# A change to a kernel

A Trainium2 kernel in Tile for eight cores. Each change is traced through the code before it is run; then its result is given, and at the end why.

## The inputs

From the reference program:

~~~python
kernel_name = 'mk_adaln_d1_jaxref_r4_0fc955'
~~~

The reference program's inputs, by name, type and shape, before any split over the cores:

~~~text
L0_attn_x: bfloat16 [2, 2048, 256]
L0_attn_ln_w: bfloat16 [256]
L0_attn_ln_b: bfloat16 [256]
L0_attn_f_W_in: bfloat16 [1024, 256]
L0_attn_f_W_conv: bfloat16 [512, 4]
L0_attn_f_b_conv: bfloat16 [512]
L0_attn_f_W_x: bfloat16 [48, 512]
L0_attn_f_W_dt: bfloat16 [512, 16]
L0_attn_f_b_dt: bfloat16 [512]
L0_attn_f_A_log: bfloat16 [512, 16]
L0_attn_f_D: bfloat16 [512]
L0_attn_f_W_out: bfloat16 [256, 512]
L0_attn_b_W_in: bfloat16 [1024, 256]
L0_attn_b_W_conv: bfloat16 [512, 4]
L0_attn_b_b_conv: bfloat16 [512]
L0_attn_b_W_x: bfloat16 [48, 512]
L0_attn_b_W_dt: bfloat16 [512, 16]
L0_attn_b_b_dt: bfloat16 [512]
L0_attn_b_A_log: bfloat16 [512, 16]
L0_attn_b_D: bfloat16 [512]
L0_attn_b_W_out: bfloat16 [256, 512]
L0_ffn_gate_w: bfloat16 [8, 256]
L0_ffn_w1: bfloat16 [8, 256, 256]
L0_ffn_b1: bfloat16 [8, 256]
L0_ffn_w2: bfloat16 [8, 256, 256]
L0_ffn_b2: bfloat16 [8, 256]
L0_ffn_w3: bfloat16 [8, 256, 256]
L0_ffn_b3: bfloat16 [8, 256]
L0_ffn_sw1: bfloat16 [512, 256]
L0_ffn_sw2: bfloat16 [512, 256]
L0_ffn_sw3: bfloat16 [256, 512]
L0_c: bfloat16 [2, 256]
L0_wmod: bfloat16 [256, 1536]
~~~

## The kernel

This version passes the check below. Parts that the changes do not touch are left out, as marked.

~~~python
import contextlib
import numpy as np
import concourse.bass as bass
import concourse.tile as tile
from concourse import mybir
F32 = mybir.dt.float32
BF16 = mybir.dt.bfloat16
AF = mybir.ActivationFunctionType
ALU = mybir.AluOpType
T, D, DI, NS, R = 2048, 256, 512, 8, 16
CH = 512
NCH = T // CH
# ... lines 13 to 15 left out
def _core_tables():
    eye = np.eye(128, dtype=np.float32)
# ... lines 18 to 28 left out
def kernel(tc, ins, outs):
# ... lines 30 to 33 left out
    G = lambda n: ins["L0_ffn_" + n]
# ... lines 35 to 41 left out
    eye_rev = np.concatenate([np.eye(128, dtype=np.float32), np.eye(128, dtype=np.float32)[::-1]], axis=1)
    cst = nc.inline_tensor(np.ascontiguousarray(eye_rev), name="eye_rev")
    ET = mybir.EngineType
    with contextlib.ExitStack() as es:
        cp = es.enter_context(tc.tile_pool(name="const", bufs=1))
        wk = es.enter_context(tc.tile_pool(name="work", bufs=2, reuse_waits="tile"))
        dp = es.enter_context(tc.tile_pool(name="dram", bufs=2, space=bass.MemoryType.DRAM))
        pm = es.enter_context(tc.tile_pool(name="pm", bufs=4, space=bass.MemoryType.PSUM))
        pb = es.enter_context(tc.tile_pool(name="pb", bufs=3, space=bass.MemoryType.PSUM))
        py = es.enter_context(tc.tile_pool(name="py", bufs=1, space=bass.MemoryType.PSUM))
        es.enter_context(tc.manual_schedule(engines={ET.PE, ET.Activation, ET.DVE, ET.Pool, ET.SP}))
        pro = tc.tile_pool(name="pro", bufs=1)
        pp = pro.__enter__()
        wide = [False]
        cnt = [0]
        def mm():
            if wide[0]:
                cnt[0] += 1
                if cnt[0] % 2:
                    return pb.tile([128, 512], F32, name="pd", tag="pd")
            return pm.tile([128, 512], F32, name="mm", tag="mm")
        xts = {}
        def load_x(c):
            xt = xts[c] = wk.tile([128, 4, 256], BF16, name="xt")
            for j in range(4):
                i = c * 4 + j
# ... lines 68 to 79 stand in the diff
        nc.scalar.dma_start(out=wmod[:, :, 0:512], in_=wm_in[:, :, 0:512])
        NV = 4 + 1 + 1 + 1 + NS
        vv, win, wxp, wdt, wou = {}, {}, {}, {}, {}
        r = lambda ap: ap.rearrange("(k p) f -> p k f", p=128)
        r1 = lambda ap: ap.rearrange("(k p o) -> p k o", p=128, o=1)
        for d in "fb":
            vv[d] = pp.tile([128, 4, NV], BF16, name="vec_" + d)
            win[d] = pp.tile([128, 8, 256], BF16, name="win_" + d)
            nc.scalar.dma_start(out=vv[d][:, :, 0:4], in_=r(P(d, "W_conv")[:, :]))
            nc.sync.dma_start(out=win[d][:, 0:4, :], in_=P(d, "W_in")[0:512, :].rearrange("(k p) f -> p k f", p=128))
        lnw = pp.tile([128, 2, 2], BF16, name="lnw")
        for i, n in enumerate(("ln_w", "ln_b")):
            nc.gpsimd.dma_start(out=lnw[:, :, i:i + 1], in_=ins["L0_attn_" + n][:].rearrange("(k p o) -> p k o", p=128, o=1))
        for d in "fb":
            t = vv[d]
            nc.gpsimd.dma_start(out=t[:, :, 4:5], in_=r1(P(d, "b_conv")[:]))
            wxp[d] = pp.tile([32, 512], BF16, name="wxp_" + d)
# ... lines 97 to 99 left out
        for d in "fb":
            t = vv[d]
            wdt[d] = pp.tile([128, 4, 16], BF16, name="wdt_" + d)
            nc.gpsimd.dma_start(out=wdt[d][:], in_=P(d, "W_dt")[:, :].rearrange("(k p) f -> p k f", p=128))
            nc.sync.dma_start(out=t[:, :, 5:6], in_=r1(P(d, "b_dt")[:]))
            nc.sync.dma_start(out=t[:, :, 6:7], in_=r1(P(d, "D")[:]))
            nc.sync.dma_start(out=t[:, :, 7:7 + NS], in_=r(P(d, "A_log")[:, bass.ds(nh * NS, NS)]))
            wou[d] = pp.tile([128, 2, 512], BF16, name="wou_" + d)
        nc.sync.dma_start(out=wmod[:, :, 512:1536], in_=wm_in[:, :, 512:1536])
        for d in "fb":
            nc.sync.dma_start(out=win[d][:, 4:8, :], in_=P(d, "W_in")[512:1024, :].rearrange("(k p) f -> p k f", p=128))
# ... lines 111 to 123 stand in the diff
            for _ in range(n):
                nc.tensor.matmul(warm[:], ones[:, 0:128], ones[:], start=True, stop=True)
        warm_pe(12)
        nc.gpsimd.memset(mhalf[:], -0.5)
        nc.gpsimd.affine_select(eye, ones[:, 0:128], pattern=[[1, 128]], compare_op=ALU.is_equal, fill=0.0, base=0, channel_multiplier=-1)
        nc.gpsimd.affine_select(rev, ones[:, 0:128], pattern=[[1, 128]], compare_op=ALU.is_equal, fill=0.0, base=-127, channel_multiplier=1)
        cS = cp.tile([128, 2, 3], BF16, name="cS")
        nc.scalar.activation(cS[:], cT[:], AF.Silu)
        ps = mm()
        for k in range(2):
            nc.tensor.matmul(ps[:], cS[:, k, 2:3].to_broadcast([128, 128]), wmod[:, k, 0:512], start=(k == 0), stop=(k == 1))
        sa_o = cp.tile([128, 256], F32, name="sa_o")
        ca_o = cp.tile([128, 256], F32, name="ca_o")
        nc.scalar.activation(ca_o[:], ps[:, 256:512], AF.Identity, bias=1.0)
        nc.scalar.copy(sa_o[:], ps[:, 0:256])
        def ln_stats(src, n, tagp):
            st = wk.tile([128, n, 6], F32, name="st", tag="st" + tagp)
            mv = wk.tile([128, n, 2], F32, name="mv", tag="mv" + tagp)
            for j in range(n):
                nc.vector.bn_stats(st[:, j, :], src[:, j, :])
                nc.vector.bn_aggr(mv[:, j, :], st[:, j, :])
            ve = wk.tile([128, n], F32, name="ve", tag="ve" + tagp)
            rs = wk.tile([128, n], F32, name="rs", tag="rs" + tagp)
            nc.gpsimd.tensor_scalar(ve[:], mv[:, :, 1], EPS, None, op0=ALU.add)
            nc.gpsimd.tensor_tensor(rs[:], ve[:], mhalf[:, 0:n], op=ALU.pow)
            return mv, rs
        def ln_norm(dst, src, mv, rs, n, act=False):
            if act:
                nb = wk.tile([128, n], F32, name="nb")
                nc.gpsimd.tensor_tensor(nb[:], mv[:, :, 0], rs[:], op=ALU.mult)
                nc.gpsimd.tensor_scalar(nb[:], nb[:], -1.0, None, op0=ALU.mult)
                yield
                yield
                for j in range(n):
                    nc.scalar.activation(dst[:, j, :], src[:, j, :], AF.Identity, scale=rs[:, j:j + 1], bias=nb[:, j:j + 1])
                return
            for j in range(n):
                nc.vector.tensor_scalar(dst[:, j, :], src[:, j, :], mv[:, j, 0:1], rs[:, j:j + 1], op0=ALU.subtract, op1=ALU.mult)
        def bc4(t, n):
            return t[:].unsqueeze(1).to_broadcast([128, n, 256])
# ... lines 164 to 200 left out
        def prep_rest():
            nc.vector.tensor_scalar(vec[:, :, 4:NV], vv["f"][:, :, 4:NV], m0, None, op0=ALU.mult)
            nc.vector.scalar_tensor_tensor(vec[:, :, 4:NV], vv["b"][:, :, 4:NV], m1, vec[:, :, 4:NV], op0=ALU.mult, op1=ALU.add)
            ps = mm()
            for k in range(4):
                for s, d in enumerate("fb"):
                    nc.tensor.matmul(ps[:, k * 32:(k + 1) * 32], wxp[d][:, k * 128:(k + 1) * 128], (S0, S1)[s][0:32, 0:32], start=(s == 0), stop=(s == 1))
# ... lines 208 to 210 left out
            ps = mm()
            for k in range(4):
                for s, d in enumerate("fb"):
                    nc.tensor.matmul(ps[0:16, k * 128:(k + 1) * 128], wdt[d][:, k, :], (S0, S1)[s], start=(s == 0), stop=(s == 1))
            nc.gpsimd.memset(wdT[:], 0.0)
            nc.vector.tensor_copy(wdT[0:16, :], ps[0:16, :])
        def prep_z():
            for i in range(2):
                ps = mm()
                for k in range(4):
                    for s, d in enumerate("fb"):
                        nc.tensor.matmul(ps[:, k * 128:(k + 1) * 128], win[d][:, 4 + k, i * 128:(i + 1) * 128], (S0, S1)[s], start=(s == 0), stop=(s == 1))
                nc.scalar.copy(wzT[:, i, :], ps[:])
                yield
        def prep_out():
            Dh = cp.tile([128, 4, 1], F32, name="Dh")
            nc.gpsimd.tensor_scalar(Dh[:], vec[:, :, 6:7], h0, None, op0=ALU.mult)
            for k in range(4):
                nc.gpsimd.tensor_scalar(dD[:, k, :], eye, Dh[:, k, :], None, op0=ALU.mult)
        def prep_wo():
            for k in range(4):
                ps = mm()
                for i in range(2):
                    for s, d in enumerate("fb"):
                        nc.tensor.matmul(ps[:, i * 128:(i + 1) * 128], wou[d][:, i, k * 128:(k + 1) * 128], (S0, S1)[s], start=(s == 0), stop=(s == 1))
                nc.scalar.copy(woT[:, k, :], ps[:, 0:256])
                yield
        xnTs, fr = {}, {}
# ... lines 239 to 245 stand in the diff
                nc.gpsimd.memset(xnT[:, :, 0:3], 0.0)
            else:
# ... lines 248 to 262 stand in the diff
            yield from ln_norm(hn, h_, mv, rs, 4, act=c > 0)
            yield
            for k in range(2):
                ps = mm()
                for j in range(4):
                    nc.tensor.matmul(ps[:, j * 128:(j + 1) * 128], hn[:, j, k * 128:(k + 1) * 128], perm, start=True, stop=True)
                nc.scalar.activation(xnT[:, k, 3:3 + CH], ps[:], AF.Identity, scale=lnwf[:, k, 0:1], bias=lnwf[:, k, 1:2])
                yield
        def front(c):
            f = fr[c] = {}
            xnT = xnTs[c]
            xc = f["xc"] = wk.tile([128, 4, CH], BF16, name="xc")
            sz = f["sz"] = wk.tile([128, 4, CH], BF16, name="sz")
            dt = f["dt"] = wk.tile([128, 4, CH], BF16, name="dt")
            dtu = wk.tile([128, 4, CH], BF16, name="dtu", bufs=1)
            uT = f["uT"] = wk.tile([128, 4, 512], BF16, name="uT")
            Cb = f["Cb"] = wk.tile([128, 8, CH], BF16, name="Cb")
            dbc = wk.tile([128, CH], BF16, name="dbc", bufs=1)
            BT = wk.tile([128, 32], BF16, name="BT")
            bcd = dp.tile([8, CH], BF16, name="bcd")
            dB = f["dB"] = []
            pxc = {}
            def conv(k, h):
                if h == 0:
                    pxc[k] = mm()
                for n, (j, i) in enumerate((j, i) for j in range(2 * h, 2 * h + 2) for i in range(2)):
# ... lines 289 to 313 stand in the diff
                dB.append(t)
            def dtproj(k):
                ps = mm()
                nc.tensor.matmul(ps[:], wdT[:, k * 128:(k + 1) * 128], dbc[:], start=True, stop=True)
                nc.scalar.activation(dt[:, k, :], ps[:], AF.Softplus, bias=vec[:, k, 5:6])
            def u(k, eng):
                eng.tensor_tensor(dtu[:, k, :], dt[:, k, :], xc[:, k, :], op=ALU.mult)
            def uTk(k):
                ps = mm()
                for j in range(4):
                    nc.tensor.matmul(ps[:, j * 128:(j + 1) * 128], dtu[:, k, j * 128:(j + 1) * 128], eye, start=True, stop=True)
                nc.scalar.copy(uT[:, :, k * 128:(k + 1) * 128], ps[:].rearrange("p (j f) -> p j f", j=4))
            if c == 0:
                for k in range(4):
# ... lines 328 to 392 stand in the diff
                pass
        modf = cp.tile([128, 2, 2, 256], F32, name="modf")
        modb = cp.tile([128, 4, 2, 256], BF16, name="modb")
        modr = {}
        for b in range(2):
            for i, n in enumerate(("ca", "cb")):
                modr[n, b] = modf[:, i, b, :]
            for i, n in enumerate(("sa", "ga", "sb", "gb")):
                modr[n, b] = modb[:, i, b, :]
        def mods():
            mrow = pp.tile([2, 6, 256], F32, name="mrow")
            mrb = pp.tile([2, 6, 256], BF16, name="mrb")
            for f in range(3):
                ps = mm()
                for k in range(2):
                    nc.tensor.matmul(ps[0:2, :], cS[:, k, 0:2], wmod[:, k, f * 512:(f + 1) * 512], start=(k == 0), stop=(k == 1))
                for i in range(2):
                    m = 2 * f + i
                    nc.scalar.activation(mrow[:, m, :], ps[0:2, i * 256:(i + 1) * 256], AF.Identity, bias=1.0 if m in (1, 4) else 0.0)
                yield
            g_ = mrow[:, 2:6:3, :]
            t1 = pp.tile([2, 2, 256], F32, name="t1")
            t2 = pp.tile([2, 2, 256], F32, name="t2")
            nc.vector.tensor_scalar(t1[:], g_, 0.0, 2.0, op0=ALU.is_ge, op1=ALU.mult)
            nc.vector.tensor_scalar(t1[:], t1[:], 1.0, None, op0=ALU.subtract)
            nc.vector.tensor_tensor(t2[:], g_, t1[:], op=ALU.mult)
            nc.vector.scalar_tensor_tensor(g_, t2[:], 0.25, t1[:], op0=ALU.max, op1=ALU.mult)
            yield
            nc.scalar.copy(mrb[:], mrow[:])
            mdf = dp.tile([2, 6, 256], F32, name="mdf")
            mdb = dp.tile([2, 6, 256], BF16, name="mdb")
            nc.sync.dma_start(out=mdf[:], in_=mrow[:])
            nc.sync.dma_start(out=mdb[:], in_=mrb[:])
            for i, m in enumerate((1, 4)):
                nc.sync.dma_start(out=modf[:, i, :, :], in_=mdf[:, m, :].unsqueeze(0).to_broadcast([128, 2, 256]))
            for i, m in enumerate((0, 2, 3, 5)):
                nc.sync.dma_start(out=modb[:, i, :, :], in_=mdb[:, m, :].unsqueeze(0).to_broadcast([128, 2, 256]))
            yield
        g0 = lnpart(0)
# ... lines 432 to 437 stand in the diff
        run(g0)
        prep_rest()
        warm_pe(4)
        g0 = front(0)
        for v in g0:
            if v == "go":
                break
        nc.scalar.activation(negA[:], vec[:, :, 7:7 + NS], AF.Exp)
        nc.vector.tensor_scalar(negA[:], negA[:], -1.0, None, op0=ALU.mult)
        prep_out()
        ffw, K = {}, {}
        def ffn_loads(fp):
            for n in ("w1", "w3", "w2"):
                ffw[n] = fp.tile([128, 2, 2048], BF16, name=n + "T")
                nc.sync.dma_start_transpose(out=ffw[n][:], in_=G(n)[:, :, :].rearrange("e r c -> (e r) c"))
            for n in ("sw1", "sw2"):
                ffw[n] = fp.tile([128, 2, 512], BF16, name=n + "T")
                nc.sync.dma_start_transpose(out=ffw[n][:], in_=G(n)[:, :])
            ffw["sw3"] = fp.tile([128, 4, 256], BF16, name="sw3T")
# ... lines 457 to 467 stand in the diff
                xd = K["xd", rd] = fp.tile([128, 2, 256], BF16, name="xd%d" % rd)
                for b in range(2):
                    if rd == 0:
                        off = b * T + 512 + pid * 128
                    else:
# ... lines 473 to 482 stand in the diff
            nc.scalar.copy(K["gwT"][:], ps[:, 32:48].rearrange("p (k e) -> p k e", k=2))
            yield
            for rd in range(2):
                xd = K["xd", rd]
                h1 = K["h1", rd] = fp.tile([128, 2, 256], F32, name="h1_%d" % rd)
                mv, rs = ln_stats(xd, 2, "f")
# ... lines 489 to 491 left out
                yield from ln_norm(h1, xd, mv, rs, 2)
                yield
                for b in range(2):
                    nc.gpsimd.tensor_tensor(h1[:, b, :], h1[:, b, :], modr["ca", b], op=ALU.mult)
                    nc.gpsimd.tensor_tensor(h1[:, b, :], h1[:, b, :], modr["sa", b], op=ALU.add)
                    yield
        ALLC = [list(range(8))]
        def a2a(fp, rd):
            rcv = fp.tile([128, 8, 256], BF16, name="rcv", tag="rcv")
            with tc.collective(replica_groups=ALLC, shared_outs=[rcv[:]], sems=1) as cc:
                (rs_,) = cc.sems
                inc = cc.remote_dma_broadcast_einops(rcv[:], snd[rd][:], remote_sem=rs_, rearrange="R p S c -> S p R c")
                cc.wait_inc(rs_, inc, acquire=[rcv[:]])
# ... lines 505 to 511 stand in the diff
                for i in range(4):
                    nc.tensor.matmul(ps[:, 0:256], rev if i >= 2 else eye, rcv[:, 4 * b + i, :], start=(i == 0), stop=(i == 3))
                nc.vector.scalar_tensor_tensor(h1[:, b, :], ps[:, 0:256], 0.5, h1[:, b, :], op0=ALU.mult, op1=ALU.add)
                nc.vector.tensor_tensor(h1[:, b, :], h1[:, b, :], modr["ga", b], op=ALU.mult)
                nc.vector.tensor_tensor(x1[:, b, :], xd[:, b, :], h1[:, b, :], op=ALU.add)
                yield
            mv, rs = ln_stats(x1, 2, "f")
            yield
            yield
            yield from ln_norm(h1, x1, mv, rs, 2)
            for b in range(2):
                nc.vector.tensor_tensor(h1[:, b, :], h1[:, b, :], modr["cb", b], op=ALU.mult)
                nc.vector.tensor_tensor(h2[:, b, :], h1[:, b, :], modr["sb", b], op=ALU.add)
            yield
            h2T = fp.tile([128, 2, 256], BF16, name="h2T")
            ps = mm()
            for k in range(2):
                for b in range(2):
# ... lines 530 to 535 stand in the diff
                for k in range(2):
                    nc.tensor.matmul(ps[:, b * 8:(b + 1) * 8], h2T[:, k, b * 128:(b + 1) * 128], K["gwT"][:, k, :], start=(k == 0), stop=(k == 1))
            nc.vector.tensor_copy(lg[:], ps[:, 0:16].rearrange("p (g e) -> p g e", g=2))
            yield
# ... lines 540 to 591 stand in the diff
                    o2 = p2[:, m * 256:(m + 1) * 256]
                    for i in range(2):
                        nc.tensor.matmul(o2, ffw["w2"][:, i, e * 256 + m * 128:e * 256 + (m + 1) * 128], hs[:, i, :], start=(i == 0), stop=(i == 1))
                    nc.scalar.activation(x2[:, m, :], o2, AF.Identity, bias=K["b12"][:, 2 + m, e:e + 1])
                p3 = mm()
                for m in range(2):
                    o3 = p3[:, m * 256:(m + 1) * 256]
                    nc.tensor.matmul(o3, K["b3d"][:, e, m * 128:(m + 1) * 128], mskT[:], start=True, stop=False)
# ... lines 600 to 645 stand in the diff
            e, pr = last
            nc.tensor.matmul(yacc[:], eye, pr, start=False, stop=True)
            yo = wk.tile([128, 4, 256], BF16, name="yo", tag="h_", bufs=1)
            yT = yo[:, 0:2, :].rearrange("p a b -> p (a b)")
            ot = yo[:, 2:4, :]
            nc.scalar.copy(yT, yacc[:])
            yield
            for b in range(2):
                ps = mm()
                for m in range(2):
                    nc.tensor.matmul(ps[:, m * 128:(m + 1) * 128], yT[:, m * 256 + b * 128:m * 256 + (b + 1) * 128], eye, start=True, stop=True)
                nc.vector.tensor_tensor(h1[:, b, :], ps[:, 0:256], modr["gb", b], op=ALU.mult)
                nc.vector.tensor_tensor(ot[:, b, :], h1[:, b, :], x1[:, b, :], op=ALU.add)
            yield
            every = dp.tile([8, 128, 512], BF16, name="every")
# ... lines 661 to 665 left out
            for b in range(2):
                o = lambda a, n: out[b, a:a + n, :].rearrange("(s p) c -> s p c", p=128)
                ee = every[:, :, b * 256:(b + 1) * 256]
                q = nc.sync if rd == 0 else (nc.sync, nc.scalar)[b]
                if rd == 0:
# ... lines 671 to 675 left out
        def out_proj(c, yg):
            for j in range(4):
                i = c * 4 + j
                ps = mm()
                for k in range(4):
                    nc.tensor.matmul(ps[:, 0:256], yg[:, k, j * 128:(j + 1) * 128], woT[:, k, :], start=(k == 0), stop=(k == 3))
                rd = 0 if 4 <= i < 12 else 1
                s = (i - 4) if rd == 0 else (i if i < 4 else i - 8)
                slot = s + dr_v * (7 - 2 * s)
                nc.scalar.copy(snd[rd][:, bass.ds(slot, 1), :], ps[:, 0:256].unsqueeze(1))
                yield
        fpx = {}
        def background(c):
            if c == 0:
                load_x(2)
                a = lnpart(1)
                for v in a:
                    yield v
                yield from front(1)
# ... lines 695 to 704 stand in the diff
            if c == 0:
                yield from prep_z()
                yield from g0
                yield from mods()
                yield from prep_wo()
                pro.__exit__(None, None, None)
                fpx["p"] = es.enter_context(tc.tile_pool(name="ffn", bufs=1, reuse_waits="tile"))
# ... lines 712 to 718 stand in the diff
                load_x(3)
                for _ in range(3):
                    yield
                yield from lnpart(3)
# ... lines 723 to 729 stand in the diff
            return u // 32, (u // 8) % 4, u % 8
        def emit_exp(u):
            c, k, n = unit(u)
            dA = dAs[u] = wk.tile([128, CH], F32, name="dA", bufs=LE + 1)
            nc.scalar.activation(dA[:], fr[c]["dt"][:, k, :], AF.Exp, scale=negA[:, k, n:n + 1])
# ... lines 735 to 746 stand in the diff
            if n % 2:
                on_dve = c < NCH - 1 and k % 2 == 1 and n == 7
                hc = wk.tile([128, 2, CH], BF16, name="hc", bufs=3)
# ... lines 750 to 756 stand in the diff
                c, k, n = unit(v)
                if kind == "acc":
                    if n == 1:
                        yps[c, k] = py.tile([128, CH], F32, name="yp", tag="yp")
                        nc.tensor.matmul(yps[c, k][:], dD[:, k, :], fr[c]["xc"][:, k, :], start=True, stop=False)
# ... lines 762 to 768 stand in the diff
                    nc.vector.tensor_tensor(ygs[c][:, k, :], yps[c, k][:], fr[c]["sz"][:, k, :], op=ALU.mult)
        nexp = [0]
        hold = [False]
        def advance(g):
            v = next(g, None)
            if v == "hold":
                hold[0] = True
            elif v == "free":
                hold[0] = False
        def exps(u):
            n = 0
            while nexp[0] < NU and (nexp[0] <= u or (not hold[0] and n < 2 and nexp[0] <= u + LE)):
                emit_exp(nexp[0])
                nexp[0] += 1
                n += 1
        for u in range(3):
            emit_exp(u)
            nexp[0] += 1
        for u in range(LD):
            emit_dB(u)
        bg = sd = iter(())
        for u in range(NU):
            c = u // 32
            if u % 32 == 0:
                run(bg)
                run(sd)
                hold[0] = False
                bg, sd = background(c), side(c)
            if u % 32 == 32 - LE and c < NCH - 1:
                run(bg)
                hold[0] = False
            exps(u + 1)
            if u + LD < NU:
                emit_dB(u + LD)
            emit_scan(u)
            emit_due(u)
            advance(bg)
            advance(sd)
        u = NU
        while todo:
            emit_due(u)
            u += 1
        run(bg)
# ... lines 812 to 815 stand in the diff
~~~

## The check

Each version is built for the chip and then run in the instruction-level simulator with its race detector on. The run must end, and the outputs must be finite and agree with the reference within bounds. A version can fail by a data race, a semaphore race, a deadlock, NaN or inf, wrong values, a read of memory that it has not written, or a refusal by the build. The simulator fills memory that was never written with NaN and refuses most reads of bytes that still belong to an earlier tile. Tile gives a tile its slot at its first write; tiles of one tag take their slots in the order in which the code first writes them, while other ready work may be reordered; a deadlock over slots is found when the kernel is built.

## Change 1, to the kernel above

~~~diff
--- before.py
+++ after.py
@@ -68,12 +68,12 @@
                 off = b_own * T + i * 128 + dr * (1920 - 256 * i)
                 nc.sync.dma_start(out=xt[:, j, :], in_=xf[bass.ds(off, 128), :])
         load_x(0)
-        cT = cp.tile([128, 2, 3], BF16, name="cT")
+        cT = pp.tile([128, 2, 3], BF16, name="cT")
         c_in = ins["L0_c"]
         for k in range(2):
             nc.scalar.dma_start(out=cT[:, k, 0:2], in_=c_in[:, k * 128:(k + 1) * 128].rearrange("b p -> p b"))
             nc.sync.dma_start(out=cT[:, k, 2:3], in_=c_in[bass.ds(b_own, 1), k * 128:(k + 1) * 128].rearrange("b p -> p b"))
-        sel_f = cp.tile([128, 388], F32, name="sel_f")
+        sel_f = pp.tile([128, 388], F32, name="sel_f")
         nc.sync.dma_start(out=sel_f[:], in_=tab[bass.ds(pid, 1), :, :].rearrange("o p f -> (o p) f"))
         wmod = pp.tile([128, 2, 1536], BF16, name="wmod")
         wm_in = ins["L0_wmod"][:, :].rearrange("(k p) f -> p k f", p=128)
@@ -111,13 +111,14 @@
         load_x(1)
         for d in "fb":
             nc.sync.dma_start(out=wou[d][:], in_=P(d, "W_out")[:, :].rearrange("(k p) f -> p k f", p=128))
-        sel = cp.tile([128, 384], BF16, name="sel")
-        perm, S0, S1 = sel[:, 0:128], sel[:, 128:256], sel[:, 256:384]
+        sel = pp.tile([128, 384], BF16, name="sel")
+        perm_t = cp.tile([128, 128], BF16, name="perm")
+        perm, S0, S1 = perm_t[:], sel[:, 128:256], sel[:, 256:384]
         m0, m1, h0 = sel_f[:, 384:385], sel_f[:, 385:386], sel_f[:, 386:387]
         er = cp.tile([128, 256], BF16, name="er")
         eye, rev = er[:, 0:128], er[:, 128:256]
         mhalf = cp.tile([128, 4], F32, name="mhalf")
-        ones = pp.tile([128, 512], BF16, name="ones")
+        ones = ones_k = cp.tile([128, 512], BF16, name="ones")
         nc.vector.memset(ones[:], 1.0)
         warm = py.tile([128, 512], F32, name="warm", tag="yp")
         def warm_pe(n):
@@ -239,7 +240,6 @@
         def lnpart(c):
             xt = xts[c]
             hn = wk.tile([128, 4, 256], BF16, name="hn", bufs=1)
-            hf = wk.tile([128, 4, 256], F32, name="hf", bufs=1)
             h_ = wk.tile([128, 4, 256], BF16, name="h_", bufs=1)
             xnT = xnTs[c] = wk.tile([128, 2, 3 + CH], BF16, name="xnT", bufs=3)
             if c == 0:
@@ -248,15 +248,25 @@
                 nc.gpsimd.tensor_copy(xnT[:, :, 0:3], xnTs[c - 1][:, :, CH:CH + 3])
             mv, rs = ln_stats(xt, 4, "a")
             yield
-            yield
-            yield from ln_norm(hn, xt, mv, rs, 4, act=c > 0)
             yield "D"
-            eng = nc.vector if c == 0 else nc.gpsimd
-            eng.tensor_tensor(hf[:], hn[:], bc4(ca_o, 4), op=ALU.mult)
-            eng.tensor_tensor(h_[:], hf[:], bc4(sa_o, 4), op=ALU.add)
             if c > 0:
-                for _ in range(4):
-                    yield
+                yield
+            if c == 0:
+                for j in range(4):
+                    hf = wk.tile([128, 2, 256], F32, name="hf", bufs=1)[:, 0, :]
+                    nc.vector.scalar_tensor_tensor(hf, xt[:, j, :], mv[:, j, 0:1], ca_o[:], op0=ALU.subtract, op1=ALU.mult)
+                    nc.vector.scalar_tensor_tensor(h_[:, j, :], hf, rs[:, j:j + 1], sa_o[:], op0=ALU.mult, op1=ALU.add)
+            else:
+                yield from ln_norm(hn, xt, mv, rs, 4, act=True)
+                yield
+                for j in range(0, 4, 2):
+                    hf = wk.tile([128, 2, 256], F32, name="hf", bufs=1)
+                    nc.gpsimd.tensor_tensor(hf[:], hn[:, j:j + 2, :], bc4(ca_o, 2), op=ALU.mult)
+                    yield
+                    nc.gpsimd.tensor_tensor(h_[:, j:j + 2, :], hf[:], bc4(sa_o, 2), op=ALU.add)
+                    yield
+                yield
+                yield
             mv, rs = ln_stats(h_, 4, "b")
             yield
             yield
@@ -289,25 +299,29 @@
                     nc.tensor.matmul(pxc[k][:], wxT[:, i, j, k * 128:(k + 1) * 128], xnT[:, i, j:j + CH], start=(h == 0 and n == 0), stop=(h == 1 and n == 3))
             def silu_x(k):
                 nc.scalar.activation(xc[:, k, :], pxc.pop(k)[:], AF.Silu, bias=vec[:, k, 4:5])
-            def zproj(k):
-                ps = mm()
+            def zmm(k):
+                ps = pxc[4 + k] = mm()
                 for i in range(2):
                     nc.tensor.matmul(ps[:], wzT[:, i, k * 128:(k + 1) * 128], xnT[:, i, 3:3 + CH], start=(i == 0), stop=(i == 1))
+            def silu_z(k):
+                ps = pxc.pop(4 + k)
                 nc.scalar.activation(sz[:, k, :], ps[:], AF.Silu)
             def xproj():
-                ps = mm()
+                ps = pxc["x"] = mm()
                 for k in range(4):
                     nc.tensor.matmul(ps[:], wpT[:, k, 0:128], xc[:, k, :], start=(k == 0), stop=(k == 3))
-                nc.vector.tensor_copy(dbc[:], ps[:])
+            def xevac():
+                nc.vector.tensor_copy(dbc[:], pxc.pop("x")[:])
                 nc.sync.dma_start(out=bcd[:], in_=dbc[16:24, :])
                 for g in range(2):
                     nc.sync.dma_start(out=Cb[:, g * 4:g * 4 + 4, :], in_=bcd[g * 4:g * 4 + 4, :].unsqueeze(0).to_broadcast([128, 4, CH]))
             def bproj():
-                ps = mm()
+                ps = pxc["b"] = mm()
                 for j in range(4):
                     for k in range(4):
                         nc.tensor.matmul(ps[:, j * 8:(j + 1) * 8], xc[:, k, j * 128:(j + 1) * 128], wpT[:, k, 128:136], start=(k == 0), stop=(k == 3))
-                nc.vector.tensor_copy(BT[:], ps[:, 0:32])
+            def bevac():
+                nc.vector.tensor_copy(BT[:], pxc.pop("b")[:, 0:32])
             def diag(j):
                 t = wk.tile([128, NS, 128], BF16, name="diag", bufs=8)
                 nc.gpsimd.affine_select(t[:], BT[:, j * 8:(j + 1) * 8].unsqueeze(2).to_broadcast([128, NS, 128]), pattern=[[0, NS], [1, 128]], compare_op=ALU.is_equal, fill=0.0, base=0, channel_multiplier=-1)
@@ -328,65 +342,69 @@
                     conv(k, 0)
                     conv(k, 1)
                     silu_x(k)
+                xproj()
                 bproj()
-                xproj()
+                xevac()
+                bevac()
                 for j in range(4):
                     diag(j)
                 for k in range(4):
                     dtproj(k)
-                for k in range(4):
-                    u(k, nc.vector)
+                u(0, nc.vector)
                 uTk(0)
                 yield "go"
                 for k in range(1, 4):
+                    u(k, nc.vector)
                     uTk(k)
                     yield
                 yield "hold"
-                for k in range(4):
-                    zproj(k)
-                    if k % 2:
-                        yield
+                for k in range(0, 4, 2):
+                    zmm(k)
+                    zmm(k + 1)
+                    yield
+                    silu_z(k)
+                    silu_z(k + 1)
                 yield "free"
                 return
             for k in range(3):
                 for h in range(2):
                     conv(k, h)
                     yield
+            yield
             yield "hold"
             for k in range(3):
                 silu_x(k)
+            zmm(0)
             conv(3, 0)
             yield
             conv(3, 1)
+            zmm(1)
+            silu_z(0)
             yield
             silu_x(3)
-            zproj(0)
-            zproj(1)
-            yield
-            zproj(2)
-            zproj(3)
+            silu_z(1)
+            zmm(2)
+            zmm(3)
+            yield
+            silu_z(2)
+            silu_z(3)
+            xproj()
             bproj()
             yield
-            xproj()
-            diag(0)
+            xevac()
+            bevac()
             yield
             for k in range(4):
                 dtproj(k)
-            diag(1)
             yield "free"
-            u(0, nc.gpsimd)
-            u(1, nc.gpsimd)
-            yield
-            u(2, nc.gpsimd)
-            u(3, nc.gpsimd)
-            yield
-            yield
-            yield
-            yield
+            for k in range(4):
+                u(k, nc.gpsimd)
+                yield
+            for j in range(4):
+                diag(j)
+                yield
             for k in range(4):
                 uTk(k)
-                if k < 2:
-                    diag(2 + k)
                 yield
         def run(g):
             for _ in g:
@@ -432,6 +450,7 @@
         while next(g0) != "D":
             pass
         nc.vector.tensor_copy(sel[:], sel_f[:, 0:384])
+        nc.vector.tensor_copy(perm, sel_f[:, 0:128])
         pc = prep_conv()
         next(g0)
         pc()
@@ -457,11 +476,10 @@
             nc.sync.dma_start_transpose(out=ffw["sw3"][:], in_=G("sw3")[:, :])
             K["b3d"] = fp.tile([128, 8, 256], BF16, name="b3d")
             nc.gpsimd.memset(K["b3d"][:], 0.0)
+            K["e"] = fp.tile([128, 2, 8], F32, name="ebase")
+            nc.gpsimd.memset(K["e"][:], float(np.e))
             K["msk"] = fp.tile([128, 2, 128], BF16, name="msk")
             nc.gpsimd.memset(K["msk"][:], 0.0)
-            K["bn"] = fp.tile([8, 3, 256], BF16, name="bn")
-            for i, n in enumerate(("b1", "b2", "gate_w")):
-                nc.sync.dma_start(out=K["bn"][:, i, :], in_=G(n)[:, :])
             for e in range(8):
                 nc.sync.dma_start(out=K["b3d"][e:e + 1, e, :], in_=G("b3")[e:e + 1, :])
             for rd in range(2):
@@ -473,10 +491,15 @@
                         off = b * T + pid * 128 + b_own * 1024
                     nc.sync.dma_start(out=xd[:, b, :], in_=xf[bass.ds(off, 128), :])
         def ffn_prep(fp):
+            bn = wk.tile([128, 4, 256], BF16, name="bn", tag="h_", bufs=1)
+            for i, n in enumerate(("b1", "b2", "gate_w")):
+                nc.sync.dma_start(out=bn[0:8, i, :], in_=G(n)[:, :])
+            for _ in range(4):
+                yield
             ps = mm()
             for i in range(3):
                 for k in range(2):
-                    nc.tensor.matmul(ps[:, (2 * i + k) * 8:(2 * i + k + 1) * 8], K["bn"][:, i, k * 128:(k + 1) * 128], eye[0:8, 0:8], start=True, stop=True)
+                    nc.tensor.matmul(ps[:, (2 * i + k) * 8:(2 * i + k + 1) * 8], bn[0:8, i, k * 128:(k + 1) * 128], eye[0:8, 0:8], start=True, stop=True)
             K["b12"] = fp.tile([128, 4, 8], F32, name="b12")
             K["gwT"] = fp.tile([128, 2, 8], BF16, name="gwT")
             nc.scalar.copy(K["b12"][:], ps[:, 0:32].rearrange("p (k e) -> p k e", k=4))
@@ -505,7 +528,7 @@
             return rcv
         def ffn(fp, rd, rcv):
             xd, h1 = K["xd", rd], K["h1", rd]
-            x1 = wk.tile([128, 4, 256], F32, name="x1", tag="hf", bufs=1)[:, 0:2, :]
+            x1 = wk.tile([128, 2, 256], F32, name="x1", tag="hf", bufs=1)
             h2 = fp.tile([128, 2, 256], BF16, name="h2")
             for b in range(2):
                 ps = mm()
@@ -530,6 +553,21 @@
                     nc.tensor.matmul(ps[:, k * 256 + b * 128:k * 256 + (b + 1) * 128], h2[:, b, k * 128:(k + 1) * 128], eye, start=True, stop=True)
             nc.scalar.copy(h2T[:], ps[:].rearrange("p (k t) -> p k t", k=2))
             yield
+            gz = wk.tile([128, 4, 256], BF16, name="gz", tag="hn", bufs=1)
+            xpb = wk.tile([128, 4, 512], BF16, name="xpb", tag="uT")
+            spend = []
+            def shared_mm(k):
+                ps = mm()
+                for h, n in enumerate(("sw1", "sw2")):
+                    for i in range(2):
+                        nc.tensor.matmul(ps[:, h * 256:(h + 1) * 256], ffw[n][:, i, k * 128:(k + 1) * 128], h2T[:, i, :], start=(i == 0), stop=(i == 1))
+                spend.append((k, ps))
+            def shared_act():
+                for k, ps in spend:
+                    s1 = fp.tile([128, 256], BF16, name="s1", bufs=2)
+                    nc.scalar.activation(s1[:], ps[:, 0:256], AF.Silu)
+                    nc.vector.tensor_tensor(gz[:, k, :], ps[:, 256:512], s1[:], op=ALU.mult)
+                spend.clear()
             lg = fp.tile([128, 2, 8], F32, name="lg")
             ps = mm()
             for b in range(2):
@@ -540,52 +578,59 @@
             mx = fp.tile([128, 2, 8], F32, name="mx")
             ex = fp.tile([128, 2, 8], F32, name="ex")
             msk = K["msk"]
-            wgt = fp.tile([128, 2, 8], BF16, name="wgt")
+            wgt = fp.tile([128, 2, 128], BF16, name="wgt")
             sm = fp.tile([128, 2], F32, name="sm")
-            nm = fp.tile([128, 2], F32, name="nm")
+            if rd:
+                for k in range(2):
+                    shared_mm(k)
             for b in range(2):
                 nc.vector.max(mx[:, b, :], lg[:, b, :])
-            nc.vector.tensor_scalar(nm[:], mx[:, :, 0], -1.0, None, op0=ALU.mult)
             for b in range(2):
-                nc.scalar.activation(ex[:, b, :], lg[:, b, :], AF.Exp, bias=nm[:, b:b + 1], accum_out=sm[:, b:b + 1])
+                nc.vector.tensor_scalar(ex[:, b, :], lg[:, b, :], mx[:, b, 0:1], None, op0=ALU.subtract)
                 nc.vector.tensor_scalar(msk[:, b, 0:8], lg[:, b, :], mx[:, b, 1:2], None, op0=ALU.is_ge)
-            yield
+            nc.gpsimd.tensor_tensor(ex[:], K["e"][:], ex[:], op=ALU.pow)
+            yield
+            yield
+            nc.vector.tensor_reduce(sm[:], ex[:], axis=mybir.AxisListType.X, op=ALU.add)
             nc.vector.reciprocal(sm[:], sm[:])
             for b in range(2):
-                nc.vector.scalar_tensor_tensor(wgt[:, b, :], ex[:, b, :], sm[:, b:b + 1], msk[:, b, 0:8], op0=ALU.mult, op1=ALU.mult)
+                nc.vector.scalar_tensor_tensor(wgt[:, b, 0:8], ex[:, b, :], sm[:, b:b + 1], msk[:, b, 0:8], op0=ALU.mult, op1=ALU.mult)
             mskT = fp.tile([128, 256], BF16, name="mskT")
             ps = mm()
             for b in range(2):
                 nc.tensor.matmul(ps[:, b * 128:(b + 1) * 128], msk[:, b, :], eye, start=True, stop=True)
             nc.vector.tensor_copy(mskT[:], ps[:, 0:256])
-            yield
-            gz = wk.tile([128, 4, 256], BF16, name="gz", tag="hn", bufs=1)
-            xsb = wk.tile([128, 4, 512], BF16, name="xsb", tag="xc")
+            xsb = [wk.tile([128, 4, 512], BF16, name="xsb", tag="xc") for _ in range(1 + rd)]
             hsb = wk.tile([128, 4, 512], BF16, name="hsb", tag="sz")
-            xpb = wk.tile([128, 4, 512], BF16, name="xpb", tag="uT")
-            v4 = lambda t, i: t[:, i, :].rearrange("p (m t) -> p m t", m=2)
-            def shared(k):
-                ps = mm()
-                for h, n in enumerate(("sw1", "sw2")):
-                    for i in range(2):
-                        nc.tensor.matmul(ps[:, h * 256:(h + 1) * 256], ffw[n][:, i, k * 128:(k + 1) * 128], h2T[:, i, :], start=(i == 0), stop=(i == 1))
-                s1 = fp.tile([128, 256], BF16, name="s1", bufs=2)
-                nc.scalar.activation(s1[:], ps[:, 0:256], AF.Silu)
-                nc.vector.tensor_tensor(gz[:, k, :], ps[:, 256:512], s1[:], op=ALU.mult)
+            v4 = lambda t, i: t[:, i % 4, :].rearrange("p (m t) -> p m t", m=2)
+            xsl = lambda e: v4(xsb[e // 4 if rd else 0], e)
+            if not rd:
+                wrow = dp.tile([8, 256], BF16, name="wrow")
+                wT = fp.tile([8, 256], BF16, name="wT")
+                ps = mm()
+                for b in range(2):
+                    nc.tensor.matmul(ps[:, b * 128:(b + 1) * 128], wgt[:, b, :], eye, start=True, stop=True)
+                nc.vector.tensor_copy(wT[:], ps[0:8, 0:256])
+                nc.sync.dma_start(out=wrow[:], in_=wT[:])
+                wbc = wk.tile([128, 8, 256], BF16, name="wbc", tag="dt")
+                nc.sync.dma_start(out=wbc[:], in_=wrow[:].unsqueeze(0).to_broadcast([128, 8, 256]))
             def scale(e):
-                wb = mm()
-                for b in range(2):
-                    nc.tensor.matmul(wb[:, b * 128:(b + 1) * 128], wgt[:, b, e:e + 1].to_broadcast([128, 128]), eye, start=True, stop=True)
-                nc.vector.tensor_tensor(v4(xsb, e % 4), wb[:, 0:256].unsqueeze(1).to_broadcast([128, 2, 256]), h2T[:], op=ALU.mult)
+                if rd:
+                    wb = mm()
+                    for b in range(2):
+                        nc.tensor.matmul(wb[:, b * 128:(b + 1) * 128], wgt[:, b, e:e + 1].to_broadcast([128, 128]), eye, start=True, stop=True)
+                    nc.vector.tensor_tensor(xsl(e), wb[:, 0:256].unsqueeze(1).to_broadcast([128, 2, 256]), h2T[:], op=ALU.mult)
+                else:
+                    nc.gpsimd.tensor_tensor(xsl(e), wbc[:, e, :].unsqueeze(1).to_broadcast([128, 2, 256]), h2T[:], op=ALU.mult)
             def up(e):
-                xs, hs = v4(xsb, e % 4), v4(hsb, e % 4)
+                xs, hs = xsl(e), v4(hsb, e)
                 ps = mm()
                 for m in range(2):
                     for i in range(2):
                         nc.tensor.matmul(ps[:, m * 256:(m + 1) * 256], ffw["w1"][:, i, e * 256 + m * 128:e * 256 + (m + 1) * 128], xs[:, i, :], start=(i == 0), stop=(i == 1))
                     nc.scalar.activation(hs[:, m, :], ps[:, m * 256:(m + 1) * 256], AF.Silu, bias=K["b12"][:, m, e:e + 1])
             def down(e):
-                xs, hs = v4(xsb, e % 4), v4(hsb, e % 4)
+                xs, hs = xsl(e), v4(hsb, e)
                 p2 = mm()
                 x2 = v4(xpb, e % 2)
                 for m in range(2):
@@ -600,46 +645,70 @@
                     for i in range(2):
                         nc.tensor.matmul(o3, ffw["w3"][:, i, e * 256 + m * 128:e * 256 + (m + 1) * 128], xs[:, i, :], start=False, stop=(i == 1))
                 pr = xpb[:, 2 + e % 2, :]
-                nc.vector.tensor_tensor(pr, p3[:], xpb[:, e % 2, :], op=ALU.mult)
+                if rd:
+                    nc.vector.tensor_tensor(pr, p3[:], xpb[:, e % 2, :], op=ALU.mult)
+                else:
+                    x3 = wk.tile([128, CH], BF16, name="x3", tag="dbc", bufs=1)
+                    nc.scalar.copy(x3[:], p3[:])
+                    nc.gpsimd.tensor_tensor(pr, x3[:], xpb[:, e % 2, :], op=ALU.mult)
                 return pr
             def acc(e, pr):
                 nc.tensor.matmul(yacc[:], eye, pr, start=(e == 0), stop=False)
-            for e in range(4):
-                scale(e)
-                yield
-            yield "hold"
-            for k in range(4):
-                shared(k)
-                if k % 2:
-                    yield
-            for e in range(4):
-                up(e)
-                if e % 2:
-                    yield
-            yield "free"
             yacc = (py if rd else pm).tile([128, 512], F32, name="yacc", tag="yp" if rd else "mm")
-            last = None
-            for e in range(4):
+            last = []
+            def step(e):
                 pr = down(e)
                 if last:
-                    acc(*last)
-                last = (e, pr)
-                yield
-                scale(e + 4)
-                yield
-            yield "hold"
-            for e in range(4, 8):
-                up(e)
-                if e % 2:
-                    yield
-            yield "free"
-            for e in range(4, 8):
-                pr = down(e)
-                acc(*last)
-                last = (e, pr)
-                yield
-                if e % 2:
-                    yield
+                    acc(*last.pop())
+                last.append((e, pr))
+            if rd:
+                shared_act()
+                for k in range(2, 4):
+                    shared_mm(k)
+                for e in range(3):
+                    scale(e)
+                shared_act()
+                up(0)
+                for e in range(8):
+                    if e + 3 < 8:
+                        scale(e + 3)
+                    if e + 1 < 8:
+                        up(e + 1)
+                    step(e)
+            else:
+                for _ in range(3):
+                    yield
+                for e in range(4):
+                    scale(e)
+                    yield
+                yield "hold"
+                shared_mm(0)
+                shared_mm(1)
+                yield
+                shared_act()
+                shared_mm(2)
+                shared_mm(3)
+                yield
+                shared_act()
+                for e in range(4):
+                    up(e)
+                    if e == 1:
+                        yield
+                yield "free"
+                for e in range(4):
+                    step(e)
+                    scale(e + 4)
+                    yield
+                yield "hold"
+                for e in range(4, 8):
+                    up(e)
+                    if e == 5:
+                        yield
+                yield "free"
+                for e in range(4, 8):
+                    step(e)
+                    yield
+            last = last[0]
             for m in range(2):
                 for k in range(4):
                     nc.tensor.matmul(yacc[:, m * 256:(m + 1) * 256], ffw["sw3"][:, k, m * 128:(m + 1) * 128], gz[:, k, :], start=False, stop=False)
@@ -695,10 +764,10 @@
             elif c < NCH - 1:
                 yield from front(c + 1)
             else:
-                for _ in range(9):
+                for _ in range(11):
                     yield
                 rcv = a2a(fpx["p"], 0)
-                for _ in range(6):
+                for _ in range(4):
                     yield
                 yield from ffn(fpx["p"], 0, rcv)
         def side(c):
@@ -712,7 +781,7 @@
                 ffn_loads(fpx["p"])
                 yield from lnpart(2)
                 return
-            for _ in range(5):
+            for _ in range(7):
                 yield
             yield from out_proj(c - 1, ygs[c - 1])
             if c == 1:
@@ -723,7 +792,7 @@
             if c == 2:
                 yield from ffn_prep(fpx["p"])
         NU = NCH * 32
-        LE, LD = 7, 2
+        LE, LD = 8, 2
         pds, dAs, hhs, yps, ygs = {}, {}, {}, {}, {}
         todo = []
         def unit(u):
@@ -735,12 +804,13 @@
         def emit_dB(u):
             c, k, n = unit(u)
             pd = pds[u] = pb.tile([128, CH], F32, name="pd", tag="pd")
+            nc.tensor.matmul(pd[:], eye, ones_k[:], start=True, stop=True)
             for j in range(4):
                 nc.tensor.matmul(pd[:, j * 128:(j + 1) * 128], fr[c]["uT"][:, j, k * 128:(k + 1) * 128], fr[c]["dB"][j][:, n, :], start=True, stop=True)
         def emit_scan(u):
             c, k, n = unit(u)
             if n % 2 == 0:
-                hhs[u // 2] = wk.tile([128, 2, CH], BF16, name="hh", bufs=3)
+                hhs[u // 2] = wk.tile([128, 2, CH], BF16, name="hh", bufs=4)
             hh = hhs[u // 2]
             init = 0.0 if c == 0 else car[:, k, n:n + 1]
             nc.vector.tensor_tensor_scan(hh[:, n % 2, :], dAs.pop(u)[:], pds.pop(u)[:], initial=init, op0=ALU.mult, op1=ALU.add)
@@ -750,7 +820,7 @@
                 (nc.vector if on_dve else nc.gpsimd).tensor_tensor(hc[:], hh[:], fr[c]["Cb"][:, n - 1:n + 1, :], op=ALU.mult)
                 if c < NCH - 1:
                     nc.scalar.copy(car[:, k, n - 1:n + 1], hh[:, :, CH - 1])
-                todo.append((u + 3, "acc", u, hc))
+                todo.append((u + 5, "acc", u, hc))
         def emit_due(u):
             while todo and todo[0][0] <= u:
                 _, kind, v, t = todo.pop(0)
@@ -762,7 +832,7 @@
                     for q in range(2):
                         nc.tensor.matmul(yps[c, k][:], eye, t[:, q, :], start=False, stop=(n == 7 and q == 1))
                     if n == 7:
-                        todo.append((u + 1, "gate", v, None))
+                        todo.insert(0, (u + 1, "gate", v, None))
                 else:
                     if k == 0:
                         ygs[c] = wk.tile([128, 4, CH], BF16, name="yg", bufs=1)
@@ -812,4 +882,7 @@
         wide[0] = True
         run(out_proj(NCH - 1, ygs[NCH - 1]))
         rcv = a2a(fpx["p"], 1)
+        hot = mm()
+        for _ in range(20):
+            nc.tensor.matmul(hot[:], eye, ones_k[:], start=True, stop=True)
         run(ffn(fpx["p"], 1, rcv))
~~~

### Trace

1. The diff, in order.
 - `cT`, `sel_f`, `sel` go from `cp` to `pp`. `perm_t` is new in `cp`, and `ones` moves to `cp` as `ones_k`.
 - `lnpart`: `hf` is halved to [128,2,256]; the yields change in number and place.
 - `front`: `zproj`, `xproj`, `bproj` are split into matmul and evacuation, and `hold` comes one yield later.
 - `perm` gets a copy before `prep_conv`.
 - `K["bn"]` becomes a `wk` tile of tag `h_`; `K["e"]` is added.
 - `ffn`: softmax by Pool `pow`, new tiles `wbc` (tag `dt`) and `x3` (tag `dbc`), and a `wrow` DRAM bounce.
 - Waits in `background(3)` and `side` change. `LE` goes 7 to 8, `hh` bufs 3 to 4, the acc delay 3 to 5, and gates are put at the front of `todo`.
 - Filler matmuls are added in `emit_dB` and at the end.

2. Do the tiles moved into `pro` outlive it? `pro.__exit__` runs in `side(0)` after `prep_wo`. The printed `S0`, `S1` readers (`prep_rest`, `prep_z`, `prep_wo`) come before it, as do `h0` in `prep_out` and `cT` in `cS`. `perm`, which `lnpart(2)` and `lnpart(3)` need later, is in `cp` and is written by `nc.vector.tensor_copy(perm, sel_f[:, 0:128])` before `lnpart(0)` reaches its matmuls. No printed late reader remains.

3. `todo` order. For k=0: the n=7 scan is at u=7, its acc at 12, and the inserted gate at 13. The next k's first acc (u=9) is due at 14, and it makes the new `yp` (bufs=1). Gate 13 precedes it. For the last k, acc is at local 36 and the gate at 37. `side` waits seven yields (32 to 38), and `out_proj` reads `yg` at 39 to 42. The next `yg` is first written at 45. These agree.

4. The filler in `emit_dB`: `start=True` over the whole `pd`, then four `start=True` matmuls overwrite all 512 columns. By the Trainium skill's PSUM page a `first_mm` matmul overwrites its output, so `pd` holds only the intended values. Its operands `eye` and `ones_k` are bf16 in SBUF.

5. `LE` = 8. Which exps are emitted before their `dt` exists? The guard is `if u % 32 == 32 - LE and c < NCH - 1: run(bg)`, now at local u=24. `exps(u + 1)` permits `nexp[0] <= u + LE` with its argument, so in iteration u it reaches unit u+9. At u=23 that is unit 32, the first of chunk 1, one iteration before the guard runs. With `LE` = 7 the guard was at 25, and iteration 24 reached unit 32 too. So the constants alone leave the same one-step gap, and only `hold` can have covered it.

6. `hold` before the change. Old `lnpart(1)` yields: 2, then 2 in `ln_norm`, "D", 4, 2, 2 in `ln_norm`, 1, 2; total 16. `front(1)` starts at u=16, its six conv yields are u=16 to 21, and "hold" comes at u=22. From u=23 `not hold[0]` is false and only `nexp[0] <= u` emits. Unit 32 then waits for `run(bg)` at 25.

7. `hold` after the change. New `lnpart(1)`: yield (0), "D" (1), yield (2), `ln_norm` with `act=True` (3, 4), yield (5), the j loop two yields each (6 to 9), two yields (10, 11), two after `ln_stats` (12, 13), `ln_norm` (14, 15), yield (16), two for k (17, 18). That is 19, so `front(1)` starts at u=19. Convs take 19 to 24, the added `yield` 25, "hold" 26. At u=23 background has not asked for a hold.

8. Can `side(0)` hold at that time? `prep_z` takes 0 and 1, `g0` takes 2 to 4, then "hold" at 5, yields at 6 and 7, "free" at 8. `mods`, `prep_wo` and `lnpart(2)` yield no "hold". So `hold[0]` is False from u=9 to u=23.

9. Does `nexp` really get there? It starts at 3 and rises by at most two an iteration: 5, 7, 9, 11, 13, 15 after u=0 to 5. It stays at 15 during the hold (u=6 to 8), then 17, 19, 21 after u=9 to 11. At u=12 the limit 13+8=21 binds and `nexp` is 22. From there it is u+10: 32 after u=22. At u=23 the argument is 24, 32 <= 32 holds, n=0, and `emit_exp(32)` is called.

10. What does it read? `unit(32)` is (1, 0, 0), so `nc.scalar.activation(dA[:], fr[c]["dt"][:, k, :], ...)` reads `fr[1]["dt"][:, 0, :]`. `front(1)` ran its head at u=19, so the dictionary entry exists and no KeyError arises. Its only writer is `dtproj`, which follows conv, `silu_x`, `xproj` and `xevac`, all run at u=24 by `run(bg)`. The exp is traced before the Softplus, and both are on the Activation engine, where the manual schedule keeps code order. No dependency makes the read follow the write. The tile has no written bytes when it is read.

11. Later chunks. For c=1 and 2, `front(c+1)` yields 6, 1, "hold" at 7, and `dtproj` runs at 13, before u=23. Only the chunk 0 to 1 boundary is hit.

12. `dA` has `LE + 1` = 9 slots and ten units can be live (u to u+9). The tenth exp waits for scan u on VectorE, which needs only earlier exps; no cycle follows.

13. Remaining places. `pow` is on Pool with SBUF operands. `wbc` is written by DMA from `wrow` after `wT`. `bn[0:8]` is written in all three read rows. `x1` matches the new `hf` shape. For `x3` ScalarE evacuates PSUM and Pool reads SBUF only.

14. Weighing: step 9 is fixed by trace-time counters, independent of machine timing, so it is certain on every schedule. The read of chunk 1's `dt` before any write is met first. It could surface as a build complaint or a stuck slot, since the slot comes only with the later Softplus, but by nature it is a read of memory never written. The forecast is failure by that read.

Verdict before the run: it reads memory that it has not written, or goes out of bounds (chance of passing: 5 in 100).

### Result

The version read memory that it had not written, or went out of bounds.

~~~text
concourse.bass_interp.WorkerFailure: Worker process crashed during simulation: 1 (exit code 1), 2 (exit code 1), 3 (exit code 1), 4 (exit code 1), 5 (exit code 1), 6 (exit code 1), 7 (exit code 1), 8 (exit code 1)
Worker 1 raised RuntimeError: Attempt to read data for sbuf tensor dt_1057 (id: 170) accessed memory that's uninitialized
(The other workers' errors are in this exception's `raised`, and on stderr.)
~~~

## Trying a fix

Steps 5 to 10 found this: dt_1057 is chunk 1's `dt`, read by `emit_exp(32)` at u=23; `31 - LE` drains first. A second unwritten read is mended too: round 0's matmul takes all 128 columns of `wgt`, though only 0:8 are written.

~~~diff
--- before.py
+++ after.py
@@ -610,5 +610,5 @@
                 ps = mm()
                 for b in range(2):
-                    nc.tensor.matmul(ps[:, b * 128:(b + 1) * 128], wgt[:, b, :], eye, start=True, stop=True)
+                    nc.tensor.matmul(ps[0:8, b * 128:(b + 1) * 128], wgt[:, b, 0:8], eye, start=True, stop=True)
                 nc.vector.tensor_copy(wT[:], ps[0:8, 0:256])
                 nc.sync.dma_start(out=wrow[:], in_=wT[:])
@@ -865,5 +865,5 @@
                 hold[0] = False
                 bg, sd = background(c), side(c)
-            if u % 32 == 32 - LE and c < NCH - 1:
+            if u % 32 == 31 - LE and c < NCH - 1:
                 run(bg)
                 hold[0] = False
~~~

At local u=23 `run(bg)` now traces every `dtproj` of the next chunk before `exps(u + 1)` can reach its first unit, whatever `hold` does. The matmul writes exactly the eight rows that `wT` copies. Draining one iteration earlier adds no tiles, and scan 22, which frees the slot of exp 31, is already traced. The remaining risk lies in the expert stage, which the failed run may not have reached. Chance of passing: 80 in 100.

The patched version passed the check.

The pass confirms the earlier drain: iteration 22 reaches unit 31 at most, and `run(bg)` at 23 precedes unit 32. The patched version was not run on a chip. The fault is cured and the lookahead of 8 kept; what is given up is one iteration over which background's tail was spread. The `wgt` hunk was not tested alone, so no run shows that the full-width read would have been refused.

## Why change 1 failed

The deciding rule is in the code: unless `hold[0]` is set, `exps` runs ahead by up to two units a call while `nexp[0] <= u + LE`, where `u` is its argument, and nothing in it asks whether `dt` exists.

In the passing kernel the same one-step gap existed at u=24 (25+7=32), but "hold" had come at u=22 and blocked it.

A chip would be harmed (not run): the Trainium skill's PSUM page calls ScalarE's queue strict FIFO, so the exp, issued before the Softplus, would compute unit 32's decay from leftover bytes.

The trace in hindsight. The cause was reached; step 9 decided it, resting on steps 5 to 8. Step 11's 7 and 13 also hold. Step 10 is false in one detail that changes nothing: not all the convs run at u=24, since the first five `conv` calls of `front(1)` are issued at u=19 to 23 and only the rest, with `dtproj`, at u=24. The patched version drains them at u=23.

Step 13 missed an open place: `wgt` became [128,2,128] with only columns 0:8 written, yet the `not rd` transpose reads `wgt[:, b, :]`, leaving 120 unwritten columns per `b`. The patched version reads only 0:8 there, and the full-width read was never reported by a run. The result settles step 14's doubt whether the build would object: it was the simulator that objected.

To carry over. When yields or a lookahead constant change in a kernel whose emission order is kept by counted yields, recount at each chunk boundary when the lookahead first reads the next chunk's tile against when its writer is issued.
